# A change to a kernel

A Trainium2 kernel in raw Bass. Each change is traced through the code before it is run; then its result is given, and at the end why.

## The inputs

The reference program's inputs, by name, type and shape:

~~~text
x: float32 [6250, 256]
src: int32 [106250]
dst: int32 [106250]
L0_gnn_W_layer: float32 [256, 256]
L0_gnn_b_layer: float32 [256]
L0_gnn_w_a1: float32 [1, 256]
L0_gnn_b_a1: float32 [1]
L0_gnn_w_a2: float32 [1, 256]
L0_gnn_b_a2: float32 [1]
L0_mix_W_qkv: float32 [256, 768]
L0_mix_b_qkv: float32 [768]
L0_mix_W_out: float32 [256, 256]
L0_mix_b_out: float32 [256]
L0_ffn_router_w: float32 [8, 256]
L0_ffn_w1: float32 [8, 682, 256]
L0_ffn_w2: float32 [8, 256, 682]
L0_ffn_w3: float32 [8, 682, 256]
~~~

## The kernel

This version passes the check below. Parts that the changes do not touch are left out, as marked.

~~~python
from contextlib import ExitStack
import concourse.bass as bass
from concourse import mybir
ALU = mybir.AluOpType
ACT = mybir.ActivationFunctionType
AX = mybir.AxisListType
F32 = mybir.dt.float32
I32 = mybir.dt.int32
BF16 = mybir.dt.bfloat16
P = 128
N = 6250
C = 256
E = 106250
NT = 49
LAST = N - 48 * P
NB = 7
SW = NB * P
# ... lines 18 to 24 left out
GT = 880
G = 4
NG = GT // G
RING = 8
# ... lines 29 to 31 left out
F = 682
# ... lines 33 to 36 left out
LATE = 2
# ... lines 38 to 42 left out
def build(nc, x, src, dst, w_h, w_hT, b_h, w_a, b_a, w_qkv, w_vT, b_qkv, w_out, b_out, b_cols, w_router, w13, w2, out):
    assert (E + NBK * 127) // P <= GT <= SW and ROWS6 < PAD0 and (2 * N + NE * 127) // P <= MT
    ctx = ExitStack()
    with ctx:
        def sem(name):
            return ctx.enter_context(nc.semaphore(name))
        psum_all = ctx.enter_context(nc.psum_tensor("psum", [P, 8 * 512], F32))
# ... lines 50 to 60 left out
        def take(region, width, dt=F32, parts=P):
            a = at[region]
            at[region] += width
            assert at[region] <= ends[region], (region, dict(at))
            v = arena[0:parts, a:a + width]
            return v if dt == F32 else v.bitcast(dt)
# ... lines 67 to 69 left out
        ident, ones, before, iota = take(4, P), take(4, P), take(4, P), take(4, P)
        zeros = take(4, 2 * TW)
        iota_i = take(4, P, I32)
        a12 = take(4, 2 * NT)
        shift = take(4, 1)
        valid = take(4, NT)
        small = take(4, 64)
# ... lines 77 to 79 left out
        zero_i = take(4, NE, I32)
        router = take(4, 2 * NE)
        token_i = take(4, NT, I32)
        spare_i, spare = take(4, 1, I32), take(4, 1)
# ... lines 84 to 89 stand in the diff
        sign_out = [r[:, h * SW // 2:(h + 1) * SW // 2].bitcast(BF16) for r in turn_r for h in range(2)]
        keys = take(1, SW, I32)
        bound = take(1, NBK)
        above = take(1, NBK + 1)
# ... lines 94 to 101 left out
        pad_step = take(1, 1)
        hist = take(1, NT)
        scan = take(1, 2 * (64 + NT))
# ... lines 105 to 111 stand in the diff
        wcat = take(2, 2 * WW)
        wnat = take(2, 2 * C)
        wa_sb = take(2, 4)
# ... lines 115 to 117 left out
        ones_b = take(2, P // 2, BF16)
        at_p = at[2]
        psum = [psum_all[:, i * 512:(i + 1) * 512] for i in range(8)]
# ... lines 121 to 125 left out
        for j in range(3):
            n = len(range(j, NT, 3))
            again[f"x2_out{j}"] = (f"h_out{j}", 16 * n)
# ... lines 129 to 132 left out
        for new, old_ in (("y_done", "h_done"), ("yo_ready", "h_taken"), ("gate_done", "qk_done"), ("mid_done", "vo_done"),
                          ("xs_turned", "q2_turned"), ("xst_ready", "q2t_ready"), ("up_done", "xn_turned"),
                          ("logits_done", "kn_ready"), ("xn2t_ready", "xnt_ready"), ("x2_ready", "base_ready")):
# ... lines 136 to 138 left out
        def S(name):
            name = again.get(name, (name, 0))[0]
            if name not in s:
                s[name] = sem(name)
            return s[name]
# ... lines 144 to 152 left out
        def phase(eng, k):
            eng.drain().then_inc(S("stage_done"), 1)
            eng.wait_ge(S("stage_done"), 5 * k)
# ... lines 156 to 170 left out
        lane_i = take(2, NT, I32)
# ... lines 172 to 180 left out
        a1_rows = take(2, P)
        a1t_at = at[4]
        a1t, same = take(4, GT), take(4, GT)
        bt_i = take(4, GT, I32)
        tile_f, tile_i = same, bt_i
        restart(2)
        acc = arena[:, R1:R1 + ACC_W]
        col_all = take(2, GT, I32)
        lane_all = take(2, GT, I32)
        lane_row = take(2, GT // 2, BF16)
        iota_b = take(2, P // 2, BF16)
        at[5], ends[5] = R3 + (NE - LATE) * 4 * F, R4
        rows_in = [take(2, G * TW) for _ in range(RING - 2)] + [take(5, G * TW) for _ in range(2)]
        hot = [take(5, G * P // 2, BF16) for _ in range(RING)]
# ... lines 195 to 203 left out
        alpha = [take(2, G) for _ in range(RING)]
# ... lines 205 to 249 left out
        tcmp = psum_all[:, 0:P * NE]
# ... lines 251 to 255 left out
            return t[j] if isinstance(j, int) else t[bass.ds(j, 1), :, :].rearrange("a p c -> (a p) c")
        block = ctx.enter_context(nc.Block())
        from_here = dict(at)
# ... lines 259 to 264 stand in the diff
        PIECES, BATCH = 5, 5
        SLOTS = PIECES * NT + 7
        LANE, GAP, EARLY = 10, 6, 2
        class Slots:
            def __init__(self, emit):
                self.emit, self.n = emit, 0
            def __call__(self, count):
                for _ in range(min(count, SLOTS - self.n)):
# ... lines 273 to 282 left out
        def first_sync(sp):
            sp.wait_ge(S("edges_cleared"), 1)
            for to, of in ((row_t, src), (col_t, dst)):
                sp.dma_start(to[:, 0:HEAD // P], of[0:HEAD].rearrange("(p t) -> p t", p=P)).then_inc(S("edges_in"), 16)
                sp.dma_start(to[0:ROWS6, HEAD // P:SW], of[HEAD:HEAD + ROWS6 * P].rearrange("(p t) -> p t", p=ROWS6))\
# ... lines 288 to 312 left out
            sp.dma_start(table_d[DUMMY:DUMMY + 1, :], zeros[0:1, 0:TW]).then_inc(S("cleared"), 16)
            sp.dma_start(out[NT * P:, :], zeros[:, 0:C]).then_inc(S("cleared"), 16)
            table_tiles = table_d[0:NT * P, :].rearrange("(t p) c -> t p c", p=P)
            sp.dma_start(xs_d[NE * REGION:NE * REGION + P, :], zeros[:, 0:TW]).then_inc(S("cleared"), 16)
            for i in range(NT):
                sp.wait_ge(S("h_taken"), i + 1)
                sp.dma_start(table_tiles[i], hb[i % 3][:, 0:TW]).then_inc(S(f"h_out{i % 3}"), 16)
                sp.wait_ge(S("base_ready"), i + 1)
# ... lines 321 to 323 left out
                sp.wait_ge(S("q2t_ready"), i + 1)
# ... lines 325 to 328 left out
            for j in range(3):
                n = len(range(j, NT, 3))
                sp.wait_ge(S(f"h_out{j}"), 16 * n)
                sp.wait_ge(S(f"base_out{j}"), 16 * n)
                sp.wait_ge(S(f"q2t_out{j}"), 16 * n)
            sp.wait_ge(S("cleared"), 16 * 3)
        def first_pool(pool):
            pool.iota(iota_i[:, :], pattern=[[1, P]], base=0, channel_multiplier=0)
            pool.iota(lane_ci[:, :], pattern=[[1, 1]], base=0, channel_multiplier=1)
            pool.memset(above[:, 0:1], float(SW))
            pool.memset(above[:, NBK:NBK + 1], float(2 * (SW * P - E) - SW * P) / P)
            pool.memset(spread[:, :], 0.0).then_inc(S("iota_ready"), 1)
            pool.iota(lane_i[:, :], pattern=[[P, NT]], base=0, channel_multiplier=1).then_inc(S("pool_lanes"), 1)
            pool.memset(ident[:, :], 0.0)
            pool.memset(before[:, :], 1.0).then_inc(S("pool_set"), 1)
            pool.wait_ge(S("pool_set"), 1)
            pool.affine_select(out=ident[:, :], in_=ident[:, :], compare_op=ALU.not_equal, fill=1.0, base=0,
# ... lines 346 to 357 left out
            for i in range(NT):
                pool.wait_ge(S("h_taken"), i + 1)
                pool.tensor_copy(a12[:, 2 * i:2 * i + 2], hb[i % 3][:, C + 1:C + 3]).then_inc(S("a12_ready"), 1)
        def first_tensor(pe):
            mm = nc.tensor.matmul
            wo = wout_sb.rearrange("p (k n) -> p k n", k=2)
            def fold():
                pe.wait_ge(S("weights_in"), 16 * 11)
                for c in range(2):
                    for j in range(2):
                        mm(psum[4][:, c * C:(c + 1) * C], wvt_sb[:, j * C + c * P:j * C + c * P + P], wo[:, j, :],
                           start=(j == 0), stop=(j == 1))
                for c in range(2):
                    for j in range(2):
                        mm(psum[5][:, 2 * c:2 * c + 2], wnat[:, j * C + c * P:j * C + c * P + P], wa_sb[:, 2 * j:2 * j + 2],
                           start=(j == 0), stop=(j == 1))
                for j in range(2):
                    mm(psum[6][:, 0:C], b_col[:, j:j + 1].to_broadcast([P, P]), wo[:, j, :], start=(j == 0), stop=(j == 1))
                for j in range(2):
                    last = mm(psum[7][:, 0:2], b_col[:, 2 + j:3 + j].to_broadcast([P, P]), wa_sb[:, 2 * j:2 * j + 2],
                              start=(j == 0), stop=(j == 1))
                last.then_inc(S("folded"), 1)
                mm(gram_ps, ident[:, :], zeros[:, 0:512], start=True, stop=False, skip_group_check=True)
                mm(ksum_ps, ident[:, :], zeros[:, 0:4], start=True, stop=False, skip_group_check=True)
            def piece(s):
                i = tile_at(s, 1)
                if i is not None:
                    pe.wait_ge(S("xn_ready"), i + 1)
                    if i > 0:
                        pe.wait_ge(S("xnt_ready"), i)
                    nc.tensor.transpose(xnt_ps[:, 0:P], xn[i % 4][:, 0:P], ident[:, :])
                    nc.tensor.transpose(xnt_ps[:, P:C], xn[i % 4][:, P:C], ident[:, :]).then_inc(S("xn_turned"), 1)
                i = tile_at(s, 11)
                if i is not None:
                    pe.wait_ge(S("kn_ready"), i + 1)
                    pe.wait_ge(S("kn2_ready"), i + 1)
                    for c in range(2):
                        mm(gram_ps[:, c * C:(c + 1) * C], xn[i % 4][:, c * P:(c + 1) * P], kn[i % 2][:, :],
                           start=False, stop=False, skip_group_check=True)
                    for c in range(2):
                        mm(ksum_ps[:, c:c + 1], kn[i % 2][:, c * P:(c + 1) * P], ones[:, 0:1],
                           start=False, stop=False, skip_group_check=True)
                    for c in range(2):
                        last = mm(ksum_ps[:, 2 + c:3 + c], kn2[i % 2][:, c * P:(c + 1) * P], ones[:, 0:1],
                                  start=False, stop=False, skip_group_check=True)
                    last.then_inc(S("gram_done"), 1)
                i = tile_at(s, 7)
                if i is not None:
                    pe.wait_ge(S("q2_ready"), i + 1)
                    pe.wait_ge(S("base_ready"), i + 1)
                    nc.tensor.transpose(q2t_ps[:, 0:P], q2[i % 2][:, 0:P], ident[:, :])
                    nc.tensor.transpose(q2t_ps[:, P:C], q2[i % 2][:, P:C], ident[:, :]).then_inc(S("q2_turned"), 1)
                i = tile_at(s, 3)
                if i is not None:
                    pe.wait_ge(S("xnt_ready"), i + 1)
                    if i > 0:
                        pe.wait_ge(S("k2_ready"), i)
                        pe.wait_ge(S("q2_ready"), i)
                    mm(qk_ps, ones_b[:, :], bias_parts[:, QK:QK + 2 * C], start=True, stop=False)
                    for c in range(2):
                        last = mm(qk_ps, xnt[i % 2][:, c * P:(c + 1) * P], wc[:, c, QK:QK + 2 * C], start=False, stop=(c == 1))
                    last.then_inc(S("qk_done"), 1)
                i = tile_at(s, 4)
                if i is not None:
                    if i > 0:
                        pe.wait_ge(S("h_taken"), i)
                    for c in range(2):
                        last = mm(h_ps[:, 0:HW], xnt[i % 2][:, c * P:(c + 1) * P], wc[:, c, H0:H0 + HW], start=(c == 0), stop=(c == 1))
                    last.then_inc(S("h_done"), 1)
                i = tile_at(s, 5)
                if i is not None:
                    if i > 0:
                        pe.wait_ge(S("base_ready"), i)
                        pe.wait_ge(S("q2t_ready"), i)
                    mm(vo_ps, ones_b[:, :], bias_parts[:, VO:VO + C], start=True, stop=False)
                    for c in range(2):
                        last = mm(vo_ps, xnt[i % 2][:, c * P:(c + 1) * P], wc[:, c, VO:VO + C], start=False, stop=(c == 1))
                    last.then_inc(S("vo_done"), 1)
            slots = Slots(piece)
            def turn_all(to, of, sem):
                for b in range(NB):
                    last = nc.tensor.transpose(to[:, b * P:(b + 1) * P], of[:, b * P:(b + 1) * P], ident[:, :])
# ... lines 440 to 447 left out
            slots(LANE)
            pe.wait_ge(S("spread_ready"), 1)
            mm(sums_ps[:, NT:NT + 1], spread[:, :], ones[:, 0:1], start=True, stop=True)
            mm(sums_ps[:, 0:NT], ones[:, :], spread[:, PAD0:PAD0 + NT], start=True, stop=True).then_inc(S("hist_sums"), 1)
# ... lines 452 to 465 stand in the diff
                if b > 4:
                    act.wait_ge(S("hist_ready"), b - 4)
                a(sign_out[b % 4], row_f[:, :], ACT.Sign, bias=bound[:, b:b + 1], accum_out=above[:, b:b + 1])\
# ... lines 469 to 474 left out
            def piece(s):
# ... lines 476 to 479 left out
                if i is not None:
                    act.wait_ge(S("norms_ready"), 2 * (i // BATCH) + 2)
                    if i > 3:
                        act.wait_ge(S("gram_done"), i - 3)
# ... lines 484 to 486 left out
                if i is not None:
# ... lines 488 to 490 left out
                    a(k2[i % 2][:, :], qk_ps[:, C:2 * C], ACT.Square, accum_out=k2s[:, i:i + 1]).then_inc(S("k2_ready"), 1)
                i = tile_at(s, 5)
                if i is not None:
# ... lines 494 to 497 left out
                    a(q2[i % 2][:, :], qk_ps[:, 0:C], ACT.Square, accum_out=q2s[:, i:i + 1]).then_inc(S("q2_ready"), 1)
                i = tile_at(s, 6)
                if i is not None:
                    act.wait_ge(S("q2_ready"), i + 1)
# ... lines 502 to 505 left out
                if i is not None:
# ... lines 507 to 509 left out
                    a(xnt[i % 2][:, :], xnt_ps, ACT.Copy).then_inc(S("xnt_ready"), 1)
                i = tile_at(s, 8)
                if i is not None:
# ... lines 513 to 515 left out
                    a(q2t[i % 3], q2t_ps, ACT.Copy).then_inc(S("q2t_ready"), 1)
                i = tile_at(s, 9)
                if i is not None:
                    act.wait_ge(S("kn_ready"), i + 1)
                    if i > 1:
                        act.wait_ge(S("gram_done"), i - 1)
                    a(kn2[i % 2][:, :], kn[i % 2][:, :], ACT.Square).then_inc(S("kn2_ready"), 1)
            slots = Slots(piece)
# ... lines 524 to 530 left out
            for j in range(LANE):
                slots(1)
# ... lines 533 to 537 left out
            for k in range(8, 18):
                D = 1 << (k - 8)
                R = turn_r[0]
                slots(EARLY)
                act.wait_ge(S("rows_turned"), 2 * (k - 8) + 1)
                if D < P:
                    a(halves(R[:, 0:512], D, 1), halves(rows_ps[:, 0:512], D, 1), ACT.Copy)
                elif D == P:
                    a(halves(R[:, 0:512], D, 1), halves(rows_ps[:, 0:512], D, 1), ACT.Copy)
                elif D == 2 * P:
                    a(R[:, 256:512], rows_ps[:, 256:512], ACT.Copy)
                else:
                    a(R[:, 384:512], rows_ps[:, 384:512], ACT.Copy)
                act.wait_ge(S("rows_turned"), 2 * (k - 8) + 2)
                if D < P:
                    last = a(halves(R[:, 512:SW], D, 1), halves(rows_ps[:, 512:SW], D, 1), ACT.Copy)
                elif D == P:
                    last = a(R[:, 640:SW], rows_ps[:, 640:SW], ACT.Copy)
                elif D == 2 * P:
                    last = a(R[:, 640:SW], rows_ps[:, 640:SW], ACT.Copy)
                else:
                    last = a(R[:, 512:SW], rows_ps[:, 512:SW], ACT.Copy)
                last.then_inc(S("rows_lifted"), 1)
                slots(GAP - EARLY + k - 7)
                T = turn_t[0]
                slots(EARLY)
                act.wait_ge(S("cols_turned"), 2 * (k - 8) + 1)
                a(halves(T[:, 0:512], 64, 1), halves(cols_ps[:, 0:512], 64, 1), ACT.Copy)
                act.wait_ge(S("cols_turned"), 2 * (k - 8) + 2)
# ... lines 567 to 572 stand in the diff
                dve.wait_ge(S(f"x_in{i % XR}"), 16 * (i // XR) + 16)
                if i > 0:
                    dve.wait_ge(S("stats_done"), i)
                v.bn_stats(st6[i % 2][:, :], x_in[i % XR][:, :]).then_inc(S("ln_steps"), 1)
# ... lines 577 to 585 left out
            def fold():
# ... lines 587 to 589 left out
                v.tensor_scalar(valid[:, :], lane_i[:, :], float(N), None, ALU.is_lt)
                for c in range(2):
                    v.tensor_reduce(mean_w[:, 2 * c:2 * c + 2], wc[:, c, QK:QK + 2 * C].rearrange("p (m n) -> p m n", m=2), AX.X, ALU.add)
                o(v.tensor_reduce(mean_w[:, 4:6], bias[:, QK:QK + 2 * C].rearrange("p (m n) -> p m n", m=2), AX.X, ALU.add))
# ... lines 594 to 624 left out
            def piece(s):
                i = tile_at(s, 5)
                if i is not None:
# ... lines 628 to 630 left out
                    if i > 2:
                        dve.wait_ge(S(f"h_out{i % 3}"), 16 * (i // 3))
                        dve.wait_ge(S("a12_ready"), i - 2)
                    v.tensor_tensor(hb[i % 3][:, :], h_ps[:, 0:HW], bias[:, H0:H0 + HW], ALU.add).then_inc(S("h_taken"), 1)
                i = tile_at(s, 6)
                if i is not None:
# ... lines 637 to 639 left out
                    v.tensor_tensor(base[i % 3], vo_ps, x_in[i % XR][:, :], ALU.add).then_inc(S("base_ready"), 1)
                i = tile_at(s, 7)
                if i is not None:
                    dve.wait_ge(S("k2_ready"), i + 1)
# ... lines 644 to 650 left out
                if i is not None:
                    dve.wait_ge(S("k_steps"), k_steps(i + 1))
                    if i > 1:
                        dve.wait_ge(S("gram_done"), i - 1)
# ... lines 655 to 662 left out
            slots = Slots(piece)
            v.memset(row_t[:, HEAD // P:SW], LAST_KEY - 63 * P)
            v.memset(col_t[:, HEAD // P:SW], DUMMY).then_inc(S("edges_cleared"), 1)
            v.memset(ones[:, :], 1.0).then_inc(S("ones_ready"), 1)
# ... lines 667 to 672 left out
            v.tensor_scalar(bound[:, :], iota[:, 0:NBK], -float(P), 0.5, ALU.mult, ALU.add)
            for j in range(7):
                last = v.tensor_scalar(bits_i[:, j:j + 1], lane_ci[:, :], j, 1, ALU.logical_shift_right, ALU.bitwise_and)
# ... lines 676 to 684 left out
            o(v.tensor_scalar(pad_step[:, :], lane_c[:, :], 256.0, float(P - 256 * PAD0 - LAST_KEY), ALU.mult, ALU.add))
# ... lines 686 to 689 left out
            o(v.tensor_scalar(pad_on[:, 0:1], bits[:, 0:1], float(1 - P), float(P - 1), ALU.mult, ALU.add))
# ... lines 691 to 694 left out
            o(v.tensor_scalar(key_t[:, :], row_t[:, :], 0x1f80, None, ALU.bitwise_and))
            dve.wait_ge(S("v_steps"), o.n)
            o(v.scalar_tensor_tensor(key_t[:, :], key_t[:, :], float(KEY_BASE), row_t[:, :], ALU.add, ALU.add))
            dve.wait_ge(S("v_steps"), o.n)
            o(v.tensor_scalar(key_t[:, :], key_t[:, :], 13, None, ALU.logical_shift_left))
            dve.wait_ge(S("v_steps"), o.n)
            o(v.tensor_tensor(key_t[:, :], key_t[:, :], col_t[:, :], ALU.bitwise_or))
            dve.wait_ge(S("v_steps"), o.n)
            def firsts():
                o(v.tensor_scalar(tiles_i[:, :], sums[:, 0:NT], float(P - 1), None, ALU.add))
                dve.wait_ge(S("v_steps"), o.n)
                o(v.tensor_scalar(tiles_i[:, :], tiles_i[:, :], 7, None, ALU.logical_shift_right))
# ... lines 707 to 716 left out
                v.tensor_copy(first[:, NT:2 * NT], scan[:, side * W + 64:side * W + W])
                v.tensor_tensor(first[:, 0:NT], scan[:, side * W + 64:side * W + W], tiles_i[:, :], ALU.subtract)\
                    .then_inc(S("first_ready"), 1)
                dve.wait_ge(S("first_ready"), 1)
            def negate(ap, by=-1.0):
                return v.tensor_scalar(ap, ap, by, None, ALU.mult)
            def exchange(to, of, lo, hi, pieces):
                v.tensor_tensor(lo(to), lo(of), hi(of), ALU.min)
                o(v.tensor_tensor(hi(to), lo(of), hi(of), ALU.max))
                slots(pieces)
                dve.wait_ge(S("v_steps"), o.n)
            def lift(to, ps, lo, hi, pieces):
                v.tensor_tensor(lo(to), lo(ps), hi(to), ALU.min)
                o(v.tensor_tensor(hi(to), lo(ps), hi(to), ALU.max))
                slots(pieces)
# ... lines 732 to 737 stand in the diff
            turn, done = 0, 0
            for k in range(1, 8):
                for j in range(k - 1, -1, -1):
# ... lines 741 to 751 left out
                elif k == 6:
# ... lines 753 to 765 left out
            o(v.tensor_scalar(pad_n[:, :], pad_n[:, :], P - 1, None, ALU.bitwise_and))
            dve.wait_ge(S("v_steps"), o.n)
            o(v.tensor_scalar(pad_n[:, :], pad_n[:, :], -1.0, float(P), ALU.mult, ALU.add))
            dve.wait_ge(S("v_steps"), o.n)
            o(v.tensor_scalar(pad_n[:, :], pad_n[:, :], P - 1, None, ALU.bitwise_and))
# ... lines 771 to 773 left out
            o(v.tensor_scalar(pad_on[:, :], pad_seq[:, :], pad_count[:, :], pad_step[:, :], ALU.is_lt, ALU.mult))
            dve.wait_ge(S("v_steps"), o.n)
            o(v.tensor_scalar(pad_key[:, :], pad_on[:, :], float(LAST_KEY + KEY_BASE), None, ALU.add))
# ... lines 777 to 779 left out
            o(v.tensor_scalar(cur[PAD0:P, HEAD // P:SW], pad_key[PAD0:P, :].bitcast(F32), flip[PAD0:P, 6:7], None, ALU.mult))
# ... lines 781 to 784 left out
            for k in range(8, 18):
                D = 1 << (k - 8)
                to = turn_r[0]
# ... lines 788 to 794 stand in the diff
                elif D == 2 * P:
                    lift(to, rows_ps, lambda x: x[:, 512:640], lambda x: x[:, 768:896], 0)
                    lift(to, rows_ps, lambda x: x[:, 0:256], lambda x: x[:, 256:512], 1)
# ... lines 798 to 800 left out
                while D > 1:
# ... lines 802 to 805 left out
                    elif D == P:
# ... lines 807 to 809 left out
                        o(v.tensor_copy(to[:, 640:768], of[:, 640:768]))
                        exchange(to, of, lambda x: x[:, 512:640], lambda x: x[:, 768:896], 0)
                        exchange(to, of, lambda x: x[:, 0:256], lambda x: x[:, 256:512], 1)
# ... lines 813 to 822 stand in the diff
                if k < 13:
                    o(negate(of, flip[:, k - 7:k - 6]))
                elif k == 13:
                    o(negate(blocks[:, 0:NB:2, :], last_sign[:, 0:1]))
                    o(negate(blocks[:, 1:NB:2, :], last_sign[:, 1:2]))
                elif k == 14:
                    o(negate(of[:, 0:P]))
                    o(negate(of[:, 3 * P:5 * P]))
                elif k == 15:
                    o(negate(of[:, 2 * P:6 * P]))
                elif k == 16:
# ... lines 834 to 850 stand in the diff
                              start=(cx == 0), stop=(cx == 1))
            last.then_inc(S("kw_done"), 1)
        def mix_vector(dve, o):
            v = nc.vector
            dve.wait_ge(S("gram_done"), NT)
# ... lines 856 to 874 left out
            dve.wait_ge(S("kw_done"), 1)
# ... lines 876 to 880 left out
            for ck in range(2):
                last = v.tensor_scalar(kw_sb[:, ck * C:(ck + 1) * C], kw_sb[:, ck * C:(ck + 1) * C], kscale[:, ck:ck + 1],
                                       float(N) ** -0.5, ALU.mult, ALU.mult)
            last.then_inc(S("kw_ready"), 1)
# ... lines 885 to 942 stand in the diff
                        t = i * G + q
                        pool.indirect_dma_start(rows_in[j][:, q * TW:(q + 1) * TW], None, table_d[:, :],
                                                bass.IndirectOffsetOnAxis(ap=col_all[:, t:t + 1], axis=0))\
                            .then_inc(S(f"rows_in{j}"), 16)
            steady(pool, step, 0)
        def gather_tensor(pe):
            mm = nc.tensor.matmul
            def step(i, j, k):
                if live(i, 2):
# ... lines 952 to 956 left out
                    for q in range(G):
                        last = mm(psum[2 + b][:, 2 * q:2 * q + 2], member[b][:, q * P:(q + 1) * P], lb[b][:, q:q + G + 2:G + 1],
                                  start=True, stop=True)
                    last.then_inc(S("edge_done"), 1)
                if live(i, 4):
                    b, g, t = j % 2, (j - 4) % RING, i - 4
                    for q in range(G):
# ... lines 964 to 966 left out
                        mm(psum[4 + q][:, 0:C + 1], weight[b][:, q * P:(q + 1) * P], rows_in[g][:, q * TW:q * TW + C + 1],
                           start=True, stop=True).then_inc(S("product_done"), 1)
                if live(i, 0):
# ... lines 970 to 972 left out
                    for q in range(G):
                        pe.wait_ge(S("masked_ready"), i * G + q + 1)
                        last = nc.tensor.transpose(psum[b][:, q * P:(q + 1) * P], masked[b][:, q * P:(q + 1) * P], ident[:, :])
                    last.then_inc(S("masked_turned"), 1)
            steady(pe, step, 4)
        def gather_scalar(act):
            a = nc.scalar.activation
            act.wait_ge(S("cols_ready"), 1)
            act.wait_ge(S("lanes_ready"), 1)
            a(acc.rearrange("p (a c) -> p a c", c=TW), zeros[:, 0:TW].unsqueeze(1).to_broadcast([P, NT, TW]), ACT.Copy)\
                .then_inc(S("acc_cleared"), 1)
            def step(i, j, k):
                if live(i, 0):
# ... lines 986 to 988 left out
                    for q in range(G):
                        a(masked[j % 2][:, q * P:(q + 1) * P], hot[j][:, q * P:(q + 1) * P], ACT.Copy,
                          scale=a2s[j % 2][:, q:q + 1]).then_inc(S("masked_ready"), 1)
                if live(i, 3):
# ... lines 993 to 1000 left out
                    for q in range(G):
                        a(weight[b][:, q * P:(q + 1) * P], hot[(j - 3) % RING][:, q * P:(q + 1) * P], ACT.Copy,
                          scale=wexp[b][:, q:q + 1]).then_inc(S("weight_ready"), 1)
                if live(i, 1):
# ... lines 1005 to 1010 left out
                    if due((i - RING) * G):
                        act.wait_ge(S("acc_done"), (i - RING) * G)
                    a(alpha[(j - 1) % RING][:, :], dm[:, :], ACT.Exp).then_inc(S("alpha_ready"), 1)
# ... lines 1014 to 1022 stand in the diff
            dve.wait_ge(S("lanes_ready"), 1)
            v.tensor_copy(lane_row[:, :], lane_all[:, :]).then_inc(S("lane_rows_ready"), 1)
            dve.wait_ge(S("lane_rows_ready"), 1)
            def exponents(i, j, part):
# ... lines 1027 to 1030 left out
                if part == 0:
                    gv = rows_in[(j - 3) % RING].rearrange("p (q c) -> p q c", c=TW)
# ... lines 1033 to 1036 left out
                elif part == 1:
# ... lines 1038 to 1042 left out
            def add(i, j, q, columns):
# ... lines 1044 to 1054 left out
                v.scalar_tensor_tensor(here, here, alpha[(j - 5) % RING][:, q:q + 1], psum[4 + q][:, 0:C + 1],
                                       ALU.mult, ALU.add).then_inc(S("acc_done"), 1)
            def step(i, j, k):
                columns = None
                if live(i, 0):
# ... lines 1060 to 1064 left out
                    v.tensor_scalar(a2s[b][:, :], gv[:, :, C + 1], shift[:, :], 0.5, ALU.add, ALU.max)
                    if due((i - RING + 1) * G):
                        dve.wait_ge(S("weight_ready"), (i - RING + 1) * G)
# ... lines 1068 to 1071 left out
                if live(i, 5):
                    _, columns = nc.values_load_multi_w_load_instructions(
                        bt_i[0:1, ds((i - 5) * G, G)], engines=(dve.engine,), min_val=0, max_val=(NT - 1) * TW,
                        skip_runtime_bounds_check_because="the table holds first columns of buckets")
                add(i, j, 0, columns)
                exponents(i, j, 0)
                if live(i, 1):
# ... lines 1079 to 1081 left out
                    v.tensor_copy(lb[b][:, 0:G], a1t[:, ds(t * G, G)])
                add(i, j, 1, columns)
                exponents(i, j, 1)
                if live(i, 1):
# ... lines 1086 to 1088 left out
                    v.tensor_reduce(tile_max[:, :], psum[b].rearrange("p (q r) -> p q r", q=G)[:, :, :], AX.X, ALU.max)\
# ... lines 1090 to 1092 left out
                if live(i, 1):
# ... lines 1094 to 1096 left out
                    v.tensor_tensor_scan(nb[b][:, :], same[:, ds(t * G, G)], tile_max[:, :], nb[1 - b][:, G - 1:G],
# ... lines 1098 to 1104 left out
                    v.scalar_tensor_tensor(lin[:, :], nb[b][:, :], shift[:, :], a1t[:, ds(t * G, G)],
                                           ALU.subtract, ALU.add).then_inc(S("lin_steps"), 1)
                add(i, j, 3, columns)
                if live(i, 1):
# ... lines 1109 to 1119 left out
                    v.tensor_tensor(dm[:, :], dm0[:, :], same[:, ds(t * G, G)], ALU.mult).then_inc(S("dm_ready"), 1)
# ... lines 1121 to 1138 left out
        def route_sync(sp):
# ... lines 1140 to 1155 left out
            for i in range(NT):
# ... lines 1157 to 1162 left out
                if r == 4 and q < 4:
                    width = LATE * 4 * F // 4
                    part = slice((NE - LATE) * 4 * F + q * width, (NE - LATE) * 4 * F + (q + 1) * width)
                    sp.dma_start(w13_sb[:, part], w13[:, part]).then_inc(S("w13_in"), 16)
# ... lines 1167 to 1179 left out
        def route_tensor(pe):
            mm = nc.tensor.matmul
# ... lines 1182 to 1191 left out
            def turn(t):
# ... lines 1193 to 1197 left out
                nc.tensor.transpose(psum[2 + t % 2][:, P:C], row[:, P:C], ident[:, :]).then_inc(S("xn2_turned"), 1)
# ... lines 1199 to 1207 left out
            def offsets(b):
# ... lines 1209 to 1212 left out
                mm(psum[6][:, 0:NE], before[:, :], lane_count[:, :], start=(b == 0), stop=True).then_inc(S("offsets_done"), 1)
# ... lines 1214 to 1224 left out
            mm(psum[7][:, 0:NE], ones[:, :], running[(NB2 - 1) % 2][:, :], start=True, stop=True).then_inc(S("totals_done"), 1)
        def route_scalar(act):
            a = nc.scalar.activation
            for i in range(NT + RB + 7):
                if 0 <= i - 4 < NT:
# ... lines 1230 to 1233 left out
                    a(xn2t[t % 2][:, :], psum[2 + t % 2][:, 0:C], ACT.Copy).then_inc(S("xn2t_ready"), 1)
# ... lines 1235 to 1409 left out
        def experts_tensor(pe):
            mm = nc.tensor.matmul
            pe.wait_ge(S("w2_in"), after("w2_in", 16 * NE))
            def turn(i):
# ... lines 1414 to 1417 left out
                nc.tensor.transpose(psum[7][:, P:C], xs[i % 2][:, P:C], ident[:, :]).then_inc(S("xs_turned"), 1)
# ... lines 1419 to 1462 left out
        def experts_scalar(act):
            a = nc.scalar.activation
            for b in range(2):
                a(gg[b][:, 5 * P:6 * P], zeros[:, 0:P], ACT.Copy).then_inc(S("gg_cleared"), 1)
            act.wait_ge(S("xs_turned"), after("xs_turned", 1))
            a(xst[0][:, :], psum[7][:, 0:C], ACT.Copy).then_inc(S("xst_ready"), 1)
            def weighted(i):
# ... lines 1470 to 1473 left out
                a(yo[i % 2][:, :], psum[6][:, 0:C], ACT.Copy, scale=slot_gate[i % 2][:, :]).then_inc(S("yo_ready"), 1)
            for i in range(MT):
# ... lines 1476 to 1484 left out
                a(up_end[i % 2][0:FL, :], mid_ps[P // 2:P // 2 + FL, P:2 * P], ACT.Copy).then_inc(S("mid_sig"), 1)
                if i + 1 < MT:
# ... lines 1487 to 1489 left out
                    a(xst[1 - i % 2][:, :], psum[7][:, 0:C], ACT.Copy).then_inc(S("xst_ready"), 1)
# ... lines 1491 to 1546 left out
        def _(sp):
            first_sync(sp)
            phase(sp, 1)
            route_sync(sp)
            phase(sp, 3)
            experts_sync(sp)
# ... lines 1553 to 1559 stand in the diff
            phase(pool, 3)
            experts_pool(pool)
        @block.vector
        def _(dve):
# ... lines 1564 to 1567 left out
            phase(dve, 1)
            gather_vector(dve)
            phase(dve, 2)
            route_vector(dve, o)
            phase(dve, 3)
            experts_vector(dve)
# ... lines 1574 to 1581 stand in the diff
            route_tensor(pe)
            phase(pe, 3)
            experts_tensor(pe)
        @block.scalar
        def _(act):
            first_scalar(act)
            mix_scalar(act)
            phase(act, 1)
            gather_scalar(act)
            phase(act, 2)
            route_scalar(act)
            phase(act, 3)
# ... lines 1594 to 1630 left out
~~~

## The check

Each version is built for the chip and then run in the instruction-level simulator with its race detector on. The run must end, and the outputs must be finite and agree with the reference within bounds. A version can fail by a data race, a semaphore race, a deadlock, NaN or inf, wrong values, a read of memory that it has not written, or a refusal by the build. The simulator fills memory that was never written with NaN and refuses most reads of bytes that still belong to an earlier tile. The race detector takes semaphore waits and drains, with what follows from them, as order. Queue order serves between TensorE's matmuls and transposes, except in the row-tile case below; on another engine it does not order a compute instruction's write after an earlier compute instruction's read, whatever the distance. It also counts as data races, when nothing orders them, two engines on one PSUM bank and 32-partition quadrant, reads included; two matmuls from different row tiles of one tiling mode into one bank and quadrant; and two Pool instructions in which different Q7 cores both read or both write the same 16 partitions, the cores being counted from each operand's start partition. A wait on an engine's compute instruction covers its earlier compute instructions. Most reads of SBUF or PSUM bytes last written under another tensor's name are refused, padding included.

## Change 1, to the kernel above

~~~diff
--- before.py
+++ after.py
@@ -84,6 +84,7 @@
         ohb, prod = arena[:, R1:R1 + GT], arena[:, R1 + GT:R1 + 2 * GT]
         row_t, col_t = take(1, SW, I32), take(1, SW, I32)
         key_t = take(1, SW, I32)
+        same_b, ohb_b = key_t[:, 0:GT // 2].bitcast(BF16), key_t[:, GT // 2:GT].bitcast(BF16)
         row_f = take(1, SW)
         turn_t = [take(1, SW) for _ in range(2)]
         turn_r = [take(1, SW) for _ in range(2)]
@@ -105,7 +106,7 @@
         tiles_i = take(1, NT, I32)
         first = take(1, 2 * NT)
         edge = take(1, 2)
-        bweight = take(1, 1)
+        bweight = take(1, 1, BF16)[:, 0:1]
         at[2] = at[1]
         QK, VO, H0, ONE, A0 = 0, 2 * C, 3 * C, 4 * C, 4 * C + 1
         WW, HW = 4 * C + 3, C + 3
@@ -259,6 +260,7 @@
         rows_ps = cols_ps = psum_all[:, 0:SW]
         sums_ps = psum_all[:, SW:SW + NT + 1]
         qk_ps, h_ps, vo_ps, q2t_ps, xnt_ps = psum[4], psum[5], psum[6][:, 0:C], psum[6][:, C:2 * C], psum[7][:, 0:C]
+        edge_ps = psum_all[0:NT, SW + NT + 1:SW + NT + 3]
         gram_ps, ksum_ps = psum[2], psum[3][:, 0:4]
         def halves(ap, d, h):
             return ap.rearrange("p (g h d) -> p g h d", h=2, d=d)[:, :, h, :]
@@ -452,14 +454,39 @@
             first_turn = (7 * 8 // 2 - 1) % 2
             for k in range(8, 18):
                 pe.wait_ge(S("to_rows"), k - 7)
+                if k == 9:
+                    pe.wait_ge(S("first_ready"), 1)
+                    for c in range(2):
+                        mm(edge_ps[:, c:c + 1], first[:, c * NT:(c + 1) * NT], ident[:, 0:1], start=True, stop=True)
                 turn_all(rows_ps, turn_t[first_turn if k == 8 else 0], "rows_turned")
                 slots(GAP + k - 7)
                 pe.wait_ge(S("to_cols"), k - 7)
                 turn_all(cols_ps, turn_r[(k - 8) % 2], "cols_turned")
                 slots(GAP + 7)
+            slots(SLOTS)
+            tables_early(pe)
             pe.wait_ge(S("to_rows"), 11)
             turn_all(rows_ps, turn_t[0], "rows_turned")
-            slots(SLOTS)
+        def tables_early(pe):
+            mm = nc.tensor.matmul
+            H = GT // 2
+            pe.wait_ge(S("a12_ready"), NT)
+            pe.wait_ge(S("k2_ready"), NT)
+            pe.wait_ge(S("q2_ready"), NT)
+            nc.tensor.transpose(psum[4][0:NT, 0:P], a12.rearrange("p (t c) -> p t c", c=2)[:, :, 1], ident[:, :])\
+                .then_inc(S("turned"), 1)
+            pe.wait_ge(S("tables_ready"), 1)
+            pe.wait_ge(S("h_taken"), NT)
+            pe.wait_ge(S("base_ready"), NT)
+            pe.wait_ge(S("q2t_ready"), NT)
+            for h in range(2):
+                last = mm(psum[5 + h][:, 0:H], ones_b[0:NT, :], same_b[0:NT, h * H:(h + 1) * H], start=True, stop=True)
+            last.then_inc(S("same_done"), 1)
+            pe.wait_ge(S("a2_least"), 1)
+            pe.wait_ge(S("xnt_ready"), NT)
+            nc.tensor.transpose(psum[7][0:1, 0:P], small[:, 0:1], ident[:, :]).then_inc(S("least_turned"), 1)
+            pe.wait_ge(S("a1_ready"), 1)
+            mm(psum[4][:, 0:H], a1_rows[0:NT, :], ohb[0:NT, 0:H], start=True, stop=True).then_inc(S("a1t_done"), 1)
         def first_scalar(act):
             a = nc.scalar.activation
             def bucket(b):
@@ -567,6 +594,15 @@
                 a(halves(T[:, 512:SW], 64, 1), halves(cols_ps[:, 512:SW], 64, 1), ACT.Copy).then_inc(S("cols_lifted"), 1)
                 slots(GAP - EARLY + 7)
             slots(SLOTS)
+            H = GT // 2
+            act.wait_ge(S("turned"), 1)
+            a(a1_rows[0:NT, :], psum[4][0:NT, 0:P], ACT.Copy).then_inc(S("a1_ready"), 1)
+            act.wait_ge(S("same_done"), 1)
+            for h in range(2):
+                last = a(same[:, h * H:(h + 1) * H], psum[5 + h][:, 0:H], ACT.Copy)
+            last.then_inc(S("same_ready"), 1)
+            act.wait_ge(S("a1t_done"), 1)
+            a(a1t[:, 0:H], psum[4][:, 0:H], ACT.Copy).then_inc(S("a1t_ready"), 1)
         def first_vector(dve, o):
             v = nc.vector
             def stats(i):
@@ -732,6 +768,18 @@
                 dve.wait_ge(S("v_steps"), o.n)
             def parts(d):
                 return (lambda x: halves(x, d, 0)), (lambda x: halves(x, d, 1))
+            def buckets(part):
+                if part == 0:
+                    o(v.tensor_copy(tile_f[:, :], tile_i[:, :]))
+                    o(v.tensor_scalar(bweight[:, :], lane_i[:, 0:1], -1.0, float(NT - 1), ALU.mult, ALU.add))
+                elif part == 1:
+                    o(v.tensor_scalar(prod[0:NT, :], tile_f[0:NT, :], edge[0:NT, 1:2], None, ALU.is_lt))
+                elif part == 2:
+                    o(v.scalar_tensor_tensor(ohb[0:NT, :], tile_f[0:NT, :], edge[0:NT, 0:1], prod[0:NT, :], ALU.is_ge, ALU.mult))
+                else:
+                    v.memset(same_b[0:NT, 0:1], 0.0)
+                    v.tensor_copy(ohb_b[0:NT, :], ohb[0:NT, :])
+                    v.tensor_tensor(same_b[0:NT, 1:GT], ohb[0:NT, 1:GT], ohb[0:NT, 0:GT - 1], ALU.mult).then_inc(S("tables_ready"), 1)
             cur = key_t.bitcast(F32)
             o(negate(cur.rearrange("p (g c) -> p g c", c=4)[:, :, 0:2]))
             dve.wait_ge(S("v_steps"), o.n)
@@ -788,7 +836,12 @@
                 if k == 8:
                     firsts()
                 slots(GAP)
+                if k in (10, 11):
+                    buckets(2 * (k - 10))
                 dve.wait_ge(S("rows_lifted"), k - 7)
+                if k == 9:
+                    dve.wait_ge(S("rows_turned"), 4)
+                    o(v.tensor_copy(edge[0:NT, :], edge_ps))
                 if D <= P:
                     w = SW if D < P else 6 * P
                     lift(to[:, 0:w], rows_ps[:, 0:w], *parts(D), 1)
@@ -813,10 +866,19 @@
                     of, turn = to, 1 - turn
                 dve.sem_inc(S("to_cols"), 1)
                 slots(GAP)
+                if k in (10, 11):
+                    buckets(2 * (k - 10) + 1)
                 dve.wait_ge(S("cols_lifted"), k - 7)
                 of, turn = turn_t[0], 1
                 lift(of, cols_ps, *parts(64), 1)
                 for j in range(5, -1, -1):
+                    if k == 17 and j == 4:
+                        dve.wait_ge(S("a12_ready"), NT)
+                        v.tensor_reduce(small[:, 0:1], a12.rearrange("p (t c) -> p t c", c=2)[:, :, 0], AX.X, ALU.min)\
+                            .then_inc(S("a2_least"), 1)
+                    if k == 17 and j == 0:
+                        dve.wait_ge(S("least_turned"), 1)
+                        o(v.tensor_reduce(small[0:1, 1:2], psum[7][0:1, 0:P], AX.X, ALU.min))
                     exchange(turn_t[turn], of, *parts(1 << j), 1)
                     of, turn = turn_t[turn], 1 - turn
                 blocks = of.rearrange("p (b c) -> p b c", c=P)
@@ -834,17 +896,27 @@
                     o(negate(of[:, 0:4 * P]))
                 dve.wait_ge(S("v_steps"), o.n)
                 dve.sem_inc(S("to_rows"), 1)
+            slots(SLOTS)
+            v.tensor_scalar(small[0:1, 2:3], small[0:1, 1:2], -1.0, 1.0, ALU.mult, ALU.add).then_inc(S("least_ready"), 1)
+            dve.wait_ge(S("gram_done"), NT)
+            dve.wait_ge(S("same_done"), 1)
             dve.wait_ge(S("rows_turned"), 2 * 11)
             o(v.tensor_copy(keys.bitcast(F32), rows_ps))
-            slots(SLOTS)
+            dve.wait_ge(S("v_steps"), o.n)
+            v.tensor_scalar(col_all[:, :], keys[:, 0:GT], 8191, None, ALU.bitwise_and).then_inc(S("cols_ready"), 1)
+            v.tensor_scalar(lane_all[:, :], keys[:, 0:GT], 13, 255, ALU.logical_shift_right, ALU.bitwise_and)\
+                .then_inc(S("lanes_ready"), 1)
         def mix_scalar(act):
             act.wait_ge(S("gt_copied"), 1)
             nc.scalar.activation(kscale[:, :], ksum_ps[:, 2:4], ACT.Sqrt)
             act.wait_ge(S("q4_ready"), NT)
             nc.scalar.activation(fac2[:, :], q4s[:, :], ACT.Sqrt).then_inc(S("roots_ready"), 1)
+            act.wait_ge(S("a1t_done"), 2)
+            nc.scalar.activation(a1t[:, GT // 2:GT], psum[7][:, 0:GT // 2], ACT.Copy).then_inc(S("a1t_ready"), 1)
         def mix_tensor(pe):
             mm = nc.tensor.matmul
             pe.wait_ge(S("gt_copied"), 1)
+            pe.wait_ge(S("a1t_ready"), 1)
             for ck in range(2):
                 for cx in range(2):
                     last = mm(psum[4][:, ck * C:(ck + 1) * C], gt_sb[:, cx * C + ck * P:cx * C + ck * P + P], wc[:, cx, VO:VO + C],
@@ -885,58 +957,36 @@
         def tables_tensor(pe):
             mm = nc.tensor.matmul
             H = GT // 2
-            pe.wait_ge(S("kw_ready"), 1)
-            pe.wait_ge(S("a12_ready"), NT)
-            nc.tensor.transpose(psum[0][0:NT, 0:P], first[:, 0:NT], ident[:, :])
-            nc.tensor.transpose(psum[0][0:NT, P:2 * P], first[:, NT:2 * NT], ident[:, :])
-            nc.tensor.transpose(psum[0][0:NT, 2 * P:3 * P], a12.rearrange("p (t c) -> p t c", c=2)[:, :, 1], ident[:, :])\
-                .then_inc(S("turned"), 1)
-            pe.wait_ge(S("a2_least"), 1)
-            nc.tensor.transpose(psum[7][0:1, 0:P], small[:, 0:1], ident[:, :]).then_inc(S("least_turned"), 1)
-            pe.wait_ge(S("tables_ready"), 1)
+            pe.wait_ge(S("least_ready"), 1)
+            mm(psum[7][:, H:H + 1], ones[0:1, :], small[0:1, 2:3], start=True, stop=True)
+            mm(psum[7][:, 0:H], a1_rows[0:NT, :], ohb[0:NT, H:GT], start=True, stop=True).then_inc(S("a1t_done"), 1)
+            pe.wait_ge(S("same_ready"), 1)
             for h in range(2):
-                mm(psum[1 + h][:, 0:H], ones[0:NT, :], prod[0:NT, h * H:(h + 1) * H], start=True, stop=True)
-                mm(psum[3 + h][:, 0:H], a1_rows[0:NT, :], ohb[0:NT, h * H:(h + 1) * H], start=True, stop=True)
-                mm(psum[5 + h][0:1, 0:H], bweight[0:NT, :], ohb[0:NT, h * H:(h + 1) * H], start=True, stop=True)
-            mm(psum[0][:, 0:1], ones[0:1, :], small[0:1, 2:3], start=True, stop=True).then_inc(S("tables_done"), 1)
+                last = mm(psum[5 + h][0:1, 0:H], bweight[0:NT, :], ohb_b[0:NT, h * H:(h + 1) * H], start=True, stop=True)
+            last.then_inc(S("tables_done"), 1)
         def tables_vector(dve, o):
             v = nc.vector
             H = GT // 2
-            o(v.tensor_copy(tile_f[:, :], tile_i[:, :]))
-            o(v.tensor_scalar(bweight[:, :], lane_i[:, 0:1], -1.0, float(NT - 1), ALU.mult, ALU.add))
-            dve.wait_ge(S("a12_ready"), NT)
-            v.tensor_reduce(small[:, 0:1], a12.rearrange("p (t c) -> p t c", c=2)[:, :, 0], AX.X, ALU.min)\
-                .then_inc(S("a2_least"), 1)
-            dve.wait_ge(S("turned"), 1)
-            v.tensor_copy(edge[0:NT, 0:1], psum[0][0:NT, 0:1])
-            v.tensor_copy(edge[0:NT, 1:2], psum[0][0:NT, P:P + 1])
-            o(v.tensor_copy(a1_rows[0:NT, :], psum[0][0:NT, 2 * P:3 * P]))
-            dve.wait_ge(S("v_steps"), o.n)
-            o(v.tensor_scalar(prod[0:NT, :], tile_f[0:NT, :], edge[0:NT, 1:2], None, ALU.is_lt))
-            dve.wait_ge(S("v_steps"), o.n)
-            o(v.scalar_tensor_tensor(ohb[0:NT, :], tile_f[0:NT, :], edge[0:NT, 0:1], prod[0:NT, :], ALU.is_ge, ALU.mult))
-            dve.wait_ge(S("least_turned"), 1)
-            o(v.tensor_reduce(small[0:1, 1:2], psum[7][0:1, 0:P], AX.X, ALU.min))
-            dve.wait_ge(S("v_steps"), o.n)
-            v.memset(prod[0:NT, 0:1], 0.0)
-            v.tensor_tensor(prod[0:NT, 1:GT], ohb[0:NT, 1:GT], ohb[0:NT, 0:GT - 1], ALU.mult)
-            v.tensor_scalar(small[0:1, 2:3], small[0:1, 1:2], -1.0, 1.0, ALU.mult, ALU.add).then_inc(S("tables_ready"), 1)
             dve.wait_ge(S("tables_done"), 1)
             for h in range(2):
-                v.tensor_copy(same[:, h * H:(h + 1) * H], psum[1 + h][:, 0:H])
-                v.tensor_copy(a1t[:, h * H:(h + 1) * H], psum[3 + h][:, 0:H])
                 v.tensor_scalar(bt_i[0:1, h * H:(h + 1) * H], psum[5 + h][0:1, 0:H], -float(TW), float((NT - 1) * TW),
                                 ALU.mult, ALU.add)
-            v.tensor_copy(shift[:, :], psum[0][:, 0:1])
+            dve.wait_ge(S("a1t_ready"), 2)
+            v.tensor_copy(shift[:, :], psum[7][:, H:H + 1])
         def steady(eng, step, lag):
             for i in range(NG + lag):
                 step(i, i % RING, i // RING)
         def live(i, lag, n=NG):
             return not isinstance(i, int) or 0 <= i - lag < n
         def gather_pool(pool):
+            for j in range(3):
+                pool.wait_ge(S(f"h_out{j}"), 16 * len(range(j, NT, 3)))
+            pool.wait_ge(S("cleared"), 16 * 3)
             pool.wait_ge(S("cols_ready"), 1)
             def step(i, j, k):
                 if live(i, 0):
+                    if i == RING - 3:
+                        pool.wait_ge(S("kw_done"), 1)
                     if due((i - RING + 1) * G):
                         pool.wait_ge(S("product_done"), (i - RING + 1) * G)
                     for q in range(G):
@@ -1014,9 +1064,6 @@
             steady(act, step, 3)
         def gather_vector(dve):
             v = nc.vector
-            v.tensor_scalar(col_all[:, :], keys[:, 0:GT], 8191, None, ALU.bitwise_and).then_inc(S("cols_ready"), 1)
-            v.tensor_scalar(lane_all[:, :], keys[:, 0:GT], 13, 255, ALU.logical_shift_right, ALU.bitwise_and)\
-                .then_inc(S("lanes_ready"), 1)
             v.memset(nb[1][:, :], 0.0)
             v.memset(lb[1][:, :], 0.0)
             v.tensor_copy(iota_b[:, :], iota[:, :])
@@ -1553,7 +1600,7 @@
         @block.gpsimd
         def _(pool):
             first_pool(pool)
-            phase(pool, 1)
+            pool.drain().then_inc(S("stage_done"), 1)
             gather_pool(pool)
             phase(pool, 2)
             dispatch_pool(pool)
@@ -1574,8 +1621,8 @@
         @block.tensor
         def _(pe):
             first_tensor(pe)
+            tables_tensor(pe)
             mix_tensor(pe)
-            tables_tensor(pe)
             phase(pe, 1)
             gather_tensor(pe)
             phase(pe, 2)
~~~

### Trace

1. Inventory, in diff order.
- `same_b`, `ohb_b`: BF16 views of `key_t` words 0..439 and 440..879.
- `bweight` becomes BF16; `edge_ps` is PSUM columns 946..947, bank 1.
- first_tensor: two edge matmuls at k=9; `slots(SLOTS)` moved ahead of the last turn; new `tables_early` on banks 4, 5, 6, 7.
- first_scalar: copies to `a1_rows`, `same`, half of `a1t`.
- first_vector: `buckets(0..3)` at k=10 and 11, the edge copy at k=9, a2 minimum at k=17, then `least_ready`, `keys`, `col_all`, `lane_all`.
- mix_scalar copies the other half of `a1t`; mix_tensor waits `a1t_ready`.
- tables_tensor and tables_vector shrink, and tables_tensor runs before mix_tensor.
- gather_pool gains waits on `h_out*`, `cleared`, `kw_done`; Pool only drains and increments `stage_done`.

2. Sizes. SW = 896 and GT = 880, so each view holds 880 BF16 values in 440 words, and 880 ≤ 896 fits `key_t`. `edge_ps` ends at 948, below 1024, and `sums_ps` ends at 946. `bweight` is a one-word take, cast to two BF16 and sliced to one. Its values NT-1-lane run from 48 to -79, exact in BF16. Both operands are BF16 in each matmul that takes one of these views: `ones_b` with `same_b`, `bweight` with `ohb_b`. Legal.

3. Edge matmul at k=9. Could another engine be in bank 1? PE waits `to_rows` ≥ 2. Vector raises that after `cols_lifted` ≥ 1 and its own `v_steps` wait, so ACT's and Vector's reads of the k=8 columns are over. Vector read `sums_ps` earlier, before `firsts()`. The product with `ident[:, 0:1]` gives row 0 of `first` as a column, what transpose column 0 gave. Vector reads `edge_ps` after `rows_lifted` ≥ 2 (ACT out of bank 1) and `rows_turned` ≥ 4 (PE's turn over, matmuls included). Later transposes touch columns 0..895 only. The next PE write waits `to_cols`, raised after `v_steps`.

4. `buckets`. Part 0 reads `tile_i`, whose writer is not printed. Is Pool's early work ordered? `dve.wait_ge(S("a12_ready"), i - 2)` has passed from tile 3, about slot 20, well before k=10; whether the iota precedes those copies is not printed. Part 1 follows part 0 with the rows lift between, whose `v_steps` wait covers `tile_f`. Part 2 reads `prod` after the column exchanges' waits. Part 3 reads `ohb` after the k=11 row exchanges. Its three writes are disjoint, and `tables_ready` on the last covers them all. `same_b` column 0 is set by memset, columns 1..879 by the multiply.

5. Overlaid bytes. If `row_t` starts at R1, `ohb` and `prod` take words 0..1759, inside `row_t` and `col_t` (0..1791) and short of `key_t` at 1792. After k=7 the printed sort uses `turn_t` and `turn_r`; `key_t` serves no printed later read. `tile_f` is `same`: Vector's reads precede `tables_ready`, PE waits that, and ACT writes `same` only after `same_done`.

6. Deadlock at k=17? Slots per k are 6 + (k-7) + 6 + 7 = k+12, and k=8..17 sums to 245. With LANE = 10 before, the total is 255 against SLOTS = 252. Before j=4, five pieces remain, so 250 slots (0..249) have run. If offset 5 means slot 5+5i, `h_taken` 49 comes at slot 245, already issued; PE's `h_done` for it is slot 244 and needs only earlier Vector work. Pool then reaches `a12_ready` 49. Before j=0, 254 requests have covered all 252 slots.

7. `least_turned`. PE needs `a12_ready`, `k2_ready`, `q2_ready`, `tables_ready`, `h_taken`, `base_ready`, `q2t_ready`, `a2_least`, `xnt_ready`. None comes from Vector after j=0. ACT lifts k=17's columns, finishes its slots, and only then waits `turned`, which PE raises first. PE then waits `a1_ready`, raised before ACT waits `same_done`. No cycle in the printed lines.

8. PSUM banks. Bank 4: `k2_ready` and `q2_ready` free it; the a12 transpose is read by ACT before `a1_ready`; the 440-column product is read before `a1t_ready` 1, which mix_tensor awaits. Bank 5 is freed by `h_taken`; bank 6 by `base_ready` and `q2t_ready`; both are read by ACT before `same_ready`, ahead of the bucket matmuls. Bank 7: `xnt_ready`, then `least_turned`, Vector's reduce, `least_ready`. Column 440 and columns 0..439 share bank 7. The second `start=True` clears bits, not data, as the Trainium skill's PSUM page states, so column 440 survives. Both matmuls start at row 0. Vector reads column 440 after `a1t_ready` 2, so not beside ACT.

9. Values. `small[0:1, 1:2]` is followed by an exchange with a `v_steps` wait before the scalar op. Sums of 0/1 in BF16 operands are exact in fp32 PSUM. The `ones_b` writer is left out; its use as the bias stationary fits all ones.

10. Phase counting. Could Pool's unwaited increment release `stage_done` ≥ 5 wrongly? Its second increment needs the gather finished, and from i=7 it waits `product_done`, which PE raises only past phase 1. The first five are therefore one per engine.

11. Pool's early gather. `table_d` rows come from the `h_out*` DMAs, all waited at 16·n, and the `DUMMY` row is within `cleared` 48, three DMAs. `col_all` is covered by `cols_ready`.

12. Does the gather overwrite live SBUF? Before `cols_ready`, Vector waits `gram_done` NT and `same_done`, which retires `xn`, `kn` and early `ones_b` use. `kw_done` precedes ring slot 5 and covers tables_tensor's `a1_rows` read. Pool does not wait `base_out*` or `q2t_out*`, previously collected by SP before phase 1. Whether `base` or `q2t` lies under `rows_in` depends on takes left out, so no fault can be claimed.

13. Weighing. No printed line yields a certain failure. The riskiest access is the early `rows_in` write; `if i == RING - 3: pool.wait_ge(S("kw_done"), 1)`, together with the `gram_done` and `same_done` waits before `cols_ready`, closes what is visible. The leftover risk is a race against an unseen overlay. The forecast is a pass.

Verdict before the run: it passes the check (chance of passing: 66 in 100).

### Result

The version passed the check. It also gave the right result on a Trainium2 chip.

## Why change 1 passed

A near version failed with a data race:

~~~text
PsumBankConflict: PSUM bank conflict (core 0): DVE READ(psum) and the earlier Activation READ(psum) both use PSUM bank 7, partitions 0-31, and nothing orders them: the earlier instruction is Activation instruction #448 and engine DVE is only synchronized with Activation instructions through #447.
Prior Instruction I-47200 : ACT Activation wait:S[a1t_done]>=2 out=[dt.float32@arena_set+49650:[[52900, 128], [1, 440]]] in=[dt.float32@psum_set+3584:[[4096, 128], [1, 440]], 0, 1, 0] func=ActivationFunctionType.Copy  update:S[a1t_ready]++1
[cut]
~~~

From that version to this one:

~~~diff
--- before.py
+++ after.py
@@ -972,5 +972,5 @@
                 v.tensor_scalar(bt_i[0:1, h * H:(h + 1) * H], psum[5 + h][0:1, 0:H], -float(TW), float((NT - 1) * TW),
                                 ALU.mult, ALU.add)
-            dve.wait_ge(S("a1t_done"), 2)
+            dve.wait_ge(S("a1t_ready"), 2)
             v.tensor_copy(shift[:, :], psum[7][:, H:H + 1])
         def steady(eng, step, lag):
~~~

The easiest place to break is bank 7. `tables_tensor` puts the shift in column H = 440 and the second half of `a1t` in columns 0 to 439, and both have a reader on another engine. `mix_scalar` copies `psum[7][:, 0:GT // 2]` after `a1t_done` reaches 2, and `tables_vector` copies `psum[7][:, H:H + 1]`. The columns are disjoint, but the check counts two engines on one bank and quadrant, reads included. The PSUM page of the Trainium skill gives the same rule for the chip and measured ScalarE and VectorE reads colliding.

The passing version has `dve.wait_ge(S("a1t_ready"), 2)`. The second increment sits on ACT's copy, so DVE reads only after ACT has left the bank. It also carries the matmuls, because that copy itself waited for `a1t_done` 2.

The near version waited `a1t_done` 2 there. That count shows only that PE has finished the two bank 7 matmuls, and says nothing of ACT's copy. The message names the pair: a DVE read, and ACT #448, which waits `S[a1t_done]>=2`, reads 440 columns from offset 3584 = 7 × 512, and updates `a1t_ready`. DVE was synchronized only through #447.

The second matmul's `start=True` keeps column 440, since it clears bits and not data.

The trace in hindsight. The forecast was right. Step 8 decided it: it placed Vector's read of column 440 after `a1t_ready` 2, "so not beside ACT", which is what the near run tests. Step 13 ranked the `rows_in` overlay as riskier and did not name bank 7.

Step 10 is false in "from i=7 it waits `product_done`": (7 - 8 + 1) × 4 = 0, so the first positive count is 4, at i = 8. Its conclusion stands.

Steps 4, 5, 6, 9 and 12 rested partly on left-out lines: the `tile_i` writer, where `row_t` starts, `tile_at`, the `ones_b` writer, and the takes behind `base` and `q2t`. The pass settles these for the simulator as to races, deadlock and values. The chip run shows only a right result there.

To carry over. To carry over: when a change packs results for two reading engines into one PSUM bank and 32-partition quadrant, check that the later reader is ordered after the earlier reader's own completion (by its own wait, or by what follows from waits and drains), not just after the matmul both consume, even if their columns are disjoint.
